# A change to a kernel

A Trainium2 kernel in raw Bass. Each change is traced through the code before it is run; then its result is given, and at the end why.

## The inputs

From the reference program:

~~~python
kernel_name = 'mk_adaln_d1_jaxref_r4_969ac7'
_drawn_inputs = setup_inputs
def setup_inputs(seed: int=0):
    np.random.seed(seed)
    _w = jnp.asarray
    def _L0_attn_setup():
        import jax, jax.numpy as jnp
        import numpy as np
        HIDDEN = 512
        NUM_HEADS = 16
        HEAD_DIM = HIDDEN // NUM_HEADS
        RANK = 64
        BATCH = 1
        SEQ = 512
        key = jax.random.key(seed)
        k1, k2, k3, k4, k5 = jax.random.split(key, 5)
        s_in = 0.02
        return {'hidden_states': jax.random.normal(k1, (BATCH, SEQ, HIDDEN), jnp.float32), 'Wq': jax.random.normal(k2, (RANK, HIDDEN), jnp.float32) * s_in, 'Wk': jax.random.normal(k3, (RANK, HIDDEN), jnp.float32) * s_in, 'Wv': jax.random.normal(k4, (HIDDEN, HIDDEN), jnp.float32) * s_in, 'Wo': jax.random.normal(k5, (HIDDEN, HIDDEN), jnp.float32) * s_in}
    _L0_attn_in = _L0_attn_setup()
    def _L0_ffn_setup():
        import math
        import jax, jax.numpy as jnp
        import numpy as np
        DIM = 512
        RANK = 8
        B, T = (4, 1024)
        def _orthogonal(key, n):
            a = jax.random.normal(key, (n, n), dtype=jnp.float32)
            q, r = jnp.linalg.qr(a)
            q = q * jnp.sign(jnp.diagonal(r))[None, :]
            return q
        key = jax.random.key(seed)
        kx, kf = jax.random.split(key)
        x = jax.random.normal(kx, (B, T, DIM), dtype=jnp.float32)
        fkeys = jax.random.split(kf, RANK)
        factors = jnp.stack([_orthogonal(fkeys[r], DIM) * (r + 1) ** (-0.5) for r in range(RANK)])
        bias = jnp.zeros((DIM,), dtype=jnp.float32)
        return {'x': x, 'factors': factors, 'bias': bias}
    _L0_ffn_in = _L0_ffn_setup()
    _L0_c = _w((lambda *s: np.random.randn(*s).astype(np.float32) * 0.05)(4, 512))
    _L0_wmod = _w((lambda *s: np.random.randn(*s).astype(np.float32) * 0.05)(512, 6 * 512) * 512 ** (-0.5))
    _d = {'L0_attn_hidden_states': _L0_attn_in['hidden_states'], 'L0_attn_Wq': _L0_attn_in['Wq'], 'L0_attn_Wk': _L0_attn_in['Wk'], 'L0_attn_Wv': _L0_attn_in['Wv'], 'L0_attn_Wo': _L0_attn_in['Wo'], 'L0_ffn_factors': _L0_ffn_in['factors'], 'L0_ffn_bias': _L0_ffn_in['bias'], 'L0_c': _L0_c, 'L0_wmod': _L0_wmod}
    _x0 = _d['L0_attn_hidden_states']
    _d['L0_attn_hidden_states'] = jax.random.normal(jax.random.fold_in(jax.random.key(seed), 1), (4, 1024, 512), dtype=_x0.dtype)
    del _x0
    return _d
def setup_inputs(seed=0):
    import zlib
    import numpy as np
    out = dict(_drawn_inputs(seed))
    spreads = {'L0_ffn_bias': (0.0, 0.877)}
    factors = {'L0_attn_Wq': 7.96, 'L0_attn_Wk': 7.449, 'L0_attn_Wv': 7.243, 'L0_attn_Wo': 7.234}
    for name, (base, spread) in spreads.items():
        noise = np.random.default_rng([zlib.crc32(name.encode()), seed]).standard_normal(out[name].shape)
        drawn = base * np.exp(spread * noise) if base else spread * noise
        out[name] = jnp.asarray(drawn.astype(out[name].dtype))
    for name, factor in factors.items():
        out[name] = (out[name] * factor).astype(out[name].dtype)
    return out
~~~

## The kernel

This version passes the check below. Parts that the changes do not touch are left out, as marked.

~~~python
from contextlib import ExitStack
import concourse.bass as bass
from concourse import mybir
F32 = mybir.dt.float32
F32R = mybir.dt.float32r
ACT = mybir.ActivationFunctionType
ALU = mybir.AluOpType
AX_X = mybir.AxisListType.X
P = 128
EPS = 1e-5
GATE_STEPS = 4
GATE_FLOOR = 0.25
SA, CA, GA, SB, CB, GB = range(6)
def adaln_block(nc, x, wqk_t, wv, wo_t, factors, bias, c_t, wmod, out):
    tokens, D = x.shape
    B = c_t.shape[1] // (D // P)
    C = D // P
    TB = tokens // B // P
    T = tokens // P
    PAIRS, PB = T // 2, TB // 2
    KEYS = TB * P
    R = wqk_t.shape[1] // 2
    NF = factors.shape[0]
    HALF = TB // 2
    FSCALE = 1.0 / float(NF) ** 0.5
# ... lines 26 to 28 left out
    gate_rows = nc.dram_tensor("gate_rows", [2, B, D], F32, kind="Internal").ap()
    with ExitStack() as ctx:
        def sb(name, shape, dt=F32, stack=ctx):
            return stack.enter_context(nc.sbuf_tensor(name, shape, dt))
        def bank(name, columns=D):
            return ctx.enter_context(nc.psum_tensor(name, [P, columns], F32))
        def sem(name):
            return ctx.enter_context(nc.semaphore(name))
        ident = sb("ident", [P, P])
        c_sb = sb("c_sb", [P, C, B])
        silu_den = sb("silu_den", [P, C, B])
        silu_c = sb("silu_c", [P, C, B])
        mod_t = sb("mod_t", [P, B, 4, C])
        stats1 = sb("stats1", [P, 2, 6])
        stats2 = sb("stats2", [P, 2, 6])
        mv1 = sb("mv1", [P, 2, 2])
        mv2 = sb("mv2", [P, 2, 2])
        ve1 = sb("ve1", [P, 2])
        ve2 = sb("ve2", [P, 2])
# ... lines 48 to 55 left out
        bias_bc = sb("bias_bc", [P, D])
# ... lines 57 to 67 left out
        gates = sb("gates", [P, 2, B, D])
        mod_rows = gates[0:B].rearrange("b a c d -> b (a c) d")
# ... lines 70 to 74 left out
            wmod_1 = sb("wmod_1", [P, C, 2 * D], F32, setup)
            wmod_2 = sb("wmod_2", [P, C, 2 * D], F32, setup)
            wqk_raw = sb("wqk_raw", [P, C, 2 * R], F32, setup)
            wv_raw = sb("wv_raw", [P, C, D], F32, setup)
            wo_raw = sb("wo_raw", [P, C, D], F32, setup)
        with ExitStack() as setup:
            sb("under_sum", [P, 3 * TB + C, D], F32, setup)
            f_sum = sb("f_sum", [P, C, D], F32, setup)
        wmod_sb = [wmod_0, wmod_1, wmod_2]
        x_ring = sb("x_ring", [P, 2 * TB, D])
        v_hi = sb("v_hi", [P, 2 * TB, D], F32R)
        v_lo = sb("v_lo", [P, 2 * TB, D], F32R)
        wv_parts = [v[:, 0:C, :] for v in (v_hi, v_lo)]
        wo_parts = [v[:, C:2 * C, :] for v in (v_hi, v_lo)]
        pt_hi = sb("pt_hi", [P, TB, P], F32R)
        pt_lo = sb("pt_lo", [P, TB, P], F32R)
# ... lines 91 to 94 left out
        ffn = sb("ffn", [P, D])
        f_hi = sb("f_hi", [P, C, D], F32R)
        f_lo = sb("f_lo", [P, C, D], F32R)
        probs = sb("probs", [P, KEYS])
# ... lines 99 to 103 left out
        ps_v = bank("ps_v")
        ps_o = bank("ps_o")
        ps_y = bank("ps_y")
        ps_qk = bank("ps_qk")
        mod_banks = [ps_s[:, 0:D], ps_s[:, D:], ps_o[:], ps_y[:], ps_o[:], ps_y[:]]
        row_of = [0, 1, 2, 4, 5, 6]
# ... lines 110 to 117 left out
        wmod_loaded = [[sem(f"wmod_loaded{i}_{k}") for k in range(C)] for i in range(3)]
# ... lines 119 to 125 left out
        gate_stored = [sem("ga_stored"), sem("gb_stored")]
        gate_loaded = [sem("ga_loaded"), sem("gb_loaded")]
        consts_set = sem("consts_set")
        ident_set = sem("ident_set")
        silu_exp, silu_steps = sem("silu_exp"), sem("silu_steps")
        weights_hi_done, weights_lo_done = sem("weights_hi_done"), sem("weights_lo_done")
        mod_acc = sem("mod_acc")
        rows_done = sem("rows_done")
        mod_tps = sem("mod_tps")
        mod_t_done = sem("mod_t_done")
        wvo_acc, wvo_hi_done, wvo_lo_done = sem("wvo_acc"), sem("wvo_hi_done"), sem("wvo_lo_done")
        wqk_hi_done, wqk_lo_done = sem("wqk_hi_done"), sem("wqk_lo_done")
        f_hi_done, f_lo_done = sem("f_hi_done"), sem("f_lo_done")
# ... lines 139 to 155 left out
        y_acc, ffn_done, gated_done, y_done = sem("y_acc"), sem("ffn_done"), sem("gated_done"), sem("y_done")
        def wait(eng, semaphore, value):
            if not isinstance(value, int) or value > 0:
                eng.wait_ge(semaphore, value)
        def wait_alone(eng, passed, semaphore, value):
            eng.wait_ge(semaphore, value)
            eng.sem_inc(passed, 1)
        def batch_of(pair):
            return (pair >> 2) & (B - 1)
        def full(ap):
            return ap.bitcast(F32)
        block = ctx.enter_context(nc.Block())
        @block.sync
        def _(sp):
            def load_x(pair):
                if not isinstance(pair, int) or pair > 0:
                    wait_alone(sp, sp_passed, x_loaded, pair * 16)
                slot = (pair & (2 * PB - 1)) * 2
                sp.dma_start(x_ring[:, bass.ds(slot, 2), :], x_pairs[pair]).then_inc(x_loaded, 16)
            def store_pair(pair):
# ... lines 176 to 178 left out
                slot = (pair & (2 * PB - 1)) * 2
                sp.dma_start(out_pairs[pair], x_ring[:, bass.ds(slot, 2), :]).then_inc(y_stored, 16)
            def load_rows(to, source, k, loaded):
                sp.dma_start(to[:, k, :], source[P * k:P * (k + 1), :]).then_inc(loaded[k], 16)
            def load_wmod(i):
                for k in range(C):
                    load_rows(wmod_sb[i], wmod[:, 2 * D * i:2 * D * (i + 1)], k, wmod_loaded[i])
            def spread_gate(i, vector):
                sp.dma_start(gate_rows[i], mod_rows[:, row_of[vector], :]).then_inc(gate_stored[i], 16)
                sp.wait_ge(gate_stored[i], 16)
                sp.dma_start(gates[:, i].rearrange("p b d -> p (b d)"), gate_rows[i].rearrange(
                    "b d -> (b d)").partition_broadcast(P)).then_inc(gate_loaded[i], 16)
            def load_v_and_o(k):
                load_rows(wv_raw, wv, k, wv_loaded)
                load_rows(wo_raw, wo_t, k, wo_loaded)
            sp.dma_start(c_sb[:].rearrange("p c b -> p (c b)"), c_t).then_inc(c_loaded, 16)
            load_wmod(0)
            load_v_and_o(0)
            load_x(0)
            for k in range(1, C):
                load_v_and_o(k)
            sp.dma_start(wqk_raw[:], wqk_t.rearrange("(c p) n -> p c n", p=P)).then_inc(wqk_loaded, 16)
            load_x(1)
            load_wmod(1)
            load_x(2)
            load_x(3)
            sp.wait_ge(mod_acc, CA + 1)
            sp.dma_start(f_sum[:], factors[0].rearrange("(c p) n -> p c n", p=P)).then_inc(f0_loaded, 16)
            load_wmod(2)
            load_x(4)
            sp.wait_ge(rows_done, 2 + GATE_STEPS)
            sp.wait_ge(mod_tps, 1)
            spread_gate(0, GA)
            load_x(5)
            sp.dma_start(bias_bc[:], bias.partition_broadcast(P)).then_inc(bias_loaded, 16)
            load_x(6)
            load_x(7)
            sp.wait_ge(rows_done, 4 + 2 * GATE_STEPS)
            sp.wait_ge(mod_tps, 2)
            spread_gate(1, GB)
            def turn_over(pair):
                store_pair(pair)
                wait_alone(sp, sp_passed, y_stored, pair * 16 + 16)
                load_x(pair + 2 * PB)
            turn_over(0)
# ... lines 224 to 227 left out
            last = PAIRS - 1
            sp.wait_ge(y_done, T - 1)
            sp.dma_start(out_pairs[last][:, 0], x_ring[:, 2 * TB - 2, :]).then_inc(last_stored, 16)
            for half in range(2):
                sp.wait_ge(last_steps, 3 * half + 3)
                sp.dma_start(out_pairs[last][:, 1, column_halves[half]],
                             x_ring[:, 2 * TB - 1, column_halves[half]]).then_inc(last_stored, 16)
            sp.wait_ge(y_stored, last * 16)
            sp.wait_ge(last_stored, 48)
        @block.tensor
        def _(pe):
            def three(acc, a, b, first, last):
                (a_hi, a_lo), (b_hi, b_lo) = a, b
                nc.tensor.matmul(acc, a_hi, b_lo, start=first, stop=False)
                nc.tensor.matmul(acc, a_lo, b_hi, start=False, stop=False)
                return nc.tensor.matmul(acc, a_hi, b_hi, start=False, stop=last)
            def transposes(acc, source, n, base=0):
                for i in range(n):
                    last = nc.tensor.transpose(acc[:, P * i:P * (i + 1)],
                                               source[:, P * (base + i):P * (base + i + 1)], ident[:])
                return last
            def modulations(vectors):
                for k in range(C):
                    for v in vectors:
                        pe.wait_ge(wmod_loaded[v // 2][k], 16)
                        last = nc.tensor.matmul(mod_banks[v][0:B, :], silu_c[:, k, :],
                                                wmod_sb[v // 2][:, k, D * (v % 2):D * (v % 2 + 1)],
                                                start=(k == 0), stop=(k == C - 1))
                        if k == C - 1:
                            last.then_inc(mod_acc, 1)
            def modulation_columns(n, vectors):
                for i, v in enumerate(vectors):
                    for k in range(C):
                        at = (i * C + k) * B
                        last = nc.tensor.transpose(mod_t_banks[n][:, at:at + B], mod_rows[:, row_of[v], P * k:P * (k + 1)],
                                                   ident[0:B, 0:B])
                last.then_inc(mod_tps, 1)
            def transpose_x(q):
                pe.wait_ge(xn_done, q + 1)
                wait(pe, h_f_done, q)
                transposes(ps_t[1], xn, C).then_inc(xt_ps, 1)
            def project_values(q, u, acc=ps_v, banks=1):
                pe.wait_ge(h_lo_done, q + 1)
                wait(pe, v_lo_done, q + 1 - banks)
                for k in range(C):
                    if isinstance(q, int) and q == 0:
                        pe.wait_ge(wvo_lo_done, k + 1)
                    h = [part[:, k, P * u:P * (u + 1)] for part in (h_hi, h_lo)]
                    last = three(acc[:], h, (wvo_hi[:, k, :], wvo_lo[:, k, :]), k == 0, k == C - 1)
                last.then_inc(v_acc, 1)
            def project_qk(pair):
                wait(pe, qk_lo_done, pair)
                for k in range(C):
                    last = three(ps_qk[:, 0:2 * P], (wqk_hi[:, k, :], wqk_lo[:, k, :]),
                                 (h_hi[:, k, :], h_lo[:, k, :]), k == 0, k == C - 1)
                last.then_inc(qk_acc, 1)
            def scores(t, u, pair):
                pe.wait_ge(qs_hi_done, pair + 1)
# ... lines 286 to 304 left out
            def transpose_h2(t):
                pe.wait_ge(x2n_done, t + 1)
                pe.wait_ge(pt_lo_done, 2 * t + 3)
                transposes(ps_t[0], x2n, C).then_inc(h2_ps, 1)
# ... lines 309 to 329 left out
            def prep_pair(pair, aside=None):
                for u in range(2):
                    if u:
                        pe.wait_ge(h_lo_done, 2 * pair + 2)
                        project_qk(pair)
                    transpose_x(2 * pair + u + 1)
                    if u and aside is not None:
                        aside()
                    project_values(2 * pair + u, u, prologue_v[u], 2)
            def step(g, u, prep=True, next_x=True, following=True, older=2):
                t = 2 * g + u
                transpose_probs(t, prep)
                if older == 2:
                    feed_forward(t - 2)
                if prep:
                    if u:
                        pe.wait_ge(h_lo_done, t + TB + 1)
                        project_qk(g + PB)
                    project_values(t + TB, u)
                if following:
                    scores(t + 1, 1 - u, g + u)
                if next_x:
                    pe.wait_ge(pt_lo_done, 2 * t + 2)
                    transpose_x(t + TB + 1)
                attend(t, g, t - 1 if older else None)
            def project_weights(k):
                pe.wait_ge(weights_hi_done, 2 * k + 2)
                pe.wait_ge(weights_lo_done, 2 * k + 2)
                for m in range(C):
                    last = three(wvo_banks[m][:], [part[:, k, P * m:P * (m + 1)] for part in wv_parts],
                                 [part[:, k, :] for part in wo_parts], k == 0, k == C - 1)
                    if k == C - 1:
                        last.then_inc(wvo_acc, 1)
            def modulate_and_score():
                pe.wait_ge(rows_done, 3 + GATE_STEPS)
                modulations((CB, GB))
                scores(0, 0, 0)
                pe.wait_ge(rows_done, 4 + GATE_STEPS)
                modulation_columns(1, (SB, CB))
            pe.wait_ge(silu_steps, 3)
            modulations((SA, CA))
            project_weights(0)
            pe.wait_ge(ident_set, 2)
            transpose_x(0)
            pe.wait_ge(rows_done, 2)
            modulation_columns(0, (SA, CA))
            for k in range(1, C):
                project_weights(k)
            pe.wait_ge(wqk_lo_done, 1)
            prep_pair(0)
            modulations((GA, SB))
            with pe.Fori(1, PB - 1) as pair:
                prep_pair(pair)
            prep_pair(PB - 1, modulate_and_score)
            pe.wait_ge(v_lo_done, TB - 1)
            pe.wait_ge(mod_t_done, 4)
            step(0, 0, older=0)
            step(0, 1, older=1)
            pe.wait_ge(rows_done, 4 + 2 * GATE_STEPS)
            with pe.Fori(1, PAIRS - PB - 1) as g:
                for u in range(2):
                    step(g, u)
            step(PAIRS - PB - 1, 0)
            step(PAIRS - PB - 1, 1, next_x=False)
            with pe.Fori(PAIRS - PB, PAIRS - 1) as g:
# ... lines 395 to 405 left out
            for half, bank_ in enumerate(last_banks):
                for k in range(C):
                    if half == 0:
                        pe.wait_ge(h2_lo_done, T + k)
                    last = three(bank_[:, 0:D // 2], (h2_hi[:, k, :], h2_lo[:, k, :]),
                                 [part[:, k, column_halves[half]] for part in (f_hi, f_lo)], k == 0, k == C - 1)
                last.then_inc(y_acc, 1)
        @block.scalar
        def _(act):
            def rounded(to, source):
                return nc.scalar.activation(to, source, ACT.Identity)
# ... lines 417 to 421 left out
            def normalize_x(q, u):
                act.wait_ge(nmr1_done, q + 1)
                wait(act, xt_ps, q)
                nc.scalar.activation(xn[:], x_ring[:, q & (2 * TB - 1), :], ACT.Identity,
                                     scale=rstd1[:, u:u + 1], bias=nmr1[:, u:u + 1]).then_inc(xn_done, 1)
            def modulate_x(q, b):
                act.wait_ge(xt_ps, q + 1)
                wait(act, h_lo_done, q)
                modulate(h_f, ps_t[1], b, 0).then_inc(h_f_done, 1)
            def values(q, acc=ps_v):
                act.wait_ge(v_acc, q + 1)
                rounded(v_hi[:, q & (2 * TB - 1), :], acc[:]).then_inc(v_hi_done, 1)
            def qk(pair):
                act.wait_ge(qk_acc, pair + 1)
                rounded(qk_hi[:, pair & (PB - 1), :], ps_qk[:, 0:2 * P]).then_inc(qk_hi_done, 1)
                rounded(k_both[0:R, pair & (2 * PB - 1), :], ps_qk[R:2 * R, 0:2 * P]).then_inc(k_hi_done, 1)
# ... lines 438 to 466 left out
            def step(g, u, prep=True, next_x=True, next_norm=True, following=True, older=2, last_pair=False,
                     aside=None):
                t = 2 * g + u
                probs_parts(t)
                if aside is not None:
                    aside()
                if prep and u:
                    qk(g + PB)
                if older:
                    normalize_x1(t - 1, 1 - u)
                if prep:
                    values(t + TB)
                if next_x:
                    modulate_x(t + TB + 1, batch_of(g + u + PB))
                if following:
                    exponentials(t + 1, 1 - u)
                    if u == 0 and not last_pair:
                        pair_q(g + 1)
                if older:
                    modulate_x1(t - 1, batch_of(g - 1 + u))
                if next_norm:
                    normalize_x(t + TB + 2, u)
            def weight_parts(k):
                act.wait_ge(wv_loaded[k], 16)
                rounded(wv_parts[0][:, k, :], wv_raw[:, k, :]).then_inc(weights_hi_done, 1)
                act.wait_ge(wo_loaded[k], 16)
                rounded(wo_parts[0][:, k, :], wo_raw[:, k, :]).then_inc(weights_hi_done, 1)
            def prep_pair(pair, first_scores=False):
                for u in range(2):
                    q = 2 * pair + u
                    if u:
                        qk(pair)
                        if first_scores:
                            pair_q(0)
                    modulate_x(q + 1, batch_of(pair + u))
                    normalize_x(q + 2, u)
                    if u and first_scores:
                        exponentials(0, 0)
                    values(q, prologue_v[u])
            act.wait_ge(c_loaded, 16)
            nc.scalar.activation(silu_den[:], c_sb[:], ACT.Exp, scale=-1.0).then_inc(silu_exp, 1)
            weight_parts(0)
# ... lines 509 to 511 left out
            weight_parts(3)
            act.wait_ge(mod_t_done, 2)
            modulate_x(0, 0)
            normalize_x(1, 1)
            act.wait_ge(wqk_loaded, 16)
            rounded(wqk_hi[:], wqk_raw[:]).then_inc(wqk_hi_done, 1)
            for m in range(C):
                act.wait_ge(wvo_acc, m + 1)
                rounded(wvo_hi[:, m, :], wvo_banks[m][:]).then_inc(wvo_hi_done, 1)
            prep_pair(0)
            with act.Fori(1, PB - 1) as pair:
                prep_pair(pair)
            prep_pair(PB - 1, first_scores=True)
            step(0, 0, older=0, aside=factor_parts)
            act.wait_ge(mod_t_done, 4)
            step(0, 1, older=1)
            with act.Fori(1, PAIRS - PB - 1) as g:
                for u in range(2):
                    step(g, u)
            step(PAIRS - PB - 1, 0, next_norm=False)
            step(PAIRS - PB - 1, 1, next_x=False, next_norm=False)
            with act.Fori(PAIRS - PB, PAIRS - 1) as g:
# ... lines 534 to 537 left out
            normalize_x1(T - 1, 1)
            act.wait_ge(h2_ps, T)
            act.wait_ge(h2_lo_done, T - 1)
            for k in range(C):
                nc.scalar.activation(h2_f[:, k, :], ps_t[0][:, P * k:P * (k + 1)], ACT.Identity,
# ... lines 543 to 545 left out
        def _(dve):
            def rest(to, whole, hi):
                return nc.vector.tensor_tensor(to, whole, full(hi), ALU.subtract)
            def x_stats(q, u):
                nc.vector.bn_stats(stats1[:, u, :], x_ring[:, q & (2 * TB - 1), :]).then_inc(stats1_done, 1)
                wait_alone(dve, dve_passed, stats1_done, q + 1)
                nc.vector.bn_aggr(mv1[:, u, :], stats1[:, u, :]).then_inc(mv1_done, 1)
            def h_parts(q, pair, u):
                dve.wait_ge(h_f_done, q + 1)
                wait(dve, qk_acc, pair)
                here = slice(P * u, P * (u + 1))
                nc.vector.tensor_copy(h_hi[:, :, here], h_f[:]).then_inc(h_hi_done, 1)
                dve.wait_ge(h_hi_done, q + 1)
                rest(h_lo[:, :, here], h_f[:], h_hi[:, :, here]).then_inc(h_lo_done, 1)
            def values(q, acc=ps_v):
                dve.wait_ge(v_hi_done, q + 1)
                slot = q & (2 * TB - 1)
                rest(v_lo[:, slot, :], acc[:], v_hi[:, slot, :]).then_inc(v_lo_done, 1)
            def qk(pair):
                dve.wait_ge(qk_hi_done, pair + 1)
                slot = pair & (PB - 1)
                dve.wait_ge(k_hi_done, pair + 1)
                rest(qk_lo[:, slot, :], ps_qk[:, 0:2 * P], qk_hi[:, slot, :]).then_inc(qk_lo_done, 1)
                dve.wait_ge(qk_lo_done, pair + 1)
                nc.vector.tensor_copy(k_both[R:2 * R, pair & (2 * PB - 1), :],
                                      full(qk_lo[R:2 * R, slot, :])).then_inc(k_lo_done, 1)
# ... lines 572 to 586 left out
            def h2_parts(t, chunks=slice(0, C), done=0, to=h2_parts_of[0]):
                hi, lo = [part[:, chunks, :] for part in to]
                source = h2_f[:, chunks, :]
                dve.wait_ge(h2_f_done, t + done + 1)
                nc.vector.tensor_copy(hi, source).then_inc(h2_hi_done, 1)
                dve.wait_ge(h2_hi_done, t + done + 1)
                rest(lo, source, hi).then_inc(h2_lo_done, 1)
            def add_attention(t, u, b):
                dve.wait_ge(exp_done, t + 1)
                nc.vector.reciprocal(rden[:, u:u + 1], rowsum[:, u:u + 1]).then_inc(rden_done, 1)
                dve.wait_ge(o_acc, t + 1)
                dve.wait_ge(rden_done, t + 1)
                nc.vector.scalar_tensor_tensor(out=attn[:], in0=ps_o[:], scalar=rden[:, u:u + 1],
                                               in1=gates[:, 0, b, :], op0=ALU.mult,
                                               op1=ALU.mult).then_inc(attn_done, 1)
                dve.wait_ge(attn_done, t + 1)
                tile = x_ring[:, t & (2 * TB - 1), :]
                nc.vector.tensor_tensor(tile, attn[:], tile, ALU.add).then_inc(x1_done, 1)
            def x1_stats(t, u):
                tile = x_ring[:, t & (2 * TB - 1), :]
                wait_alone(dve, dve_passed, x1_done, t + 1)
                nc.vector.bn_stats(stats2[:, u, :], tile).then_inc(stats2_done, 1)
                wait_alone(dve, dve_passed, stats2_done, t + 1)
                nc.vector.bn_aggr(mv2[:, u, :], stats2[:, u, :]).then_inc(mv2_done, 1)
            def factor_rests():
                for k in range(C):
                    dve.wait_ge(f_hi_done, k + 1)
                    rest(f_lo[:, k, :], f_sum[:, k, :], f_hi[:, k, :]).then_inc(f_lo_done, 1)
            def ffn_out(t, acc=ps_y):
                dve.wait_ge(y_acc, t + 1)
                wait(dve, y_done, t)
                nc.vector.scalar_tensor_tensor(out=ffn[:], in0=acc[:], scalar=FSCALE, in1=bias_bc[:],
                                               op0=ALU.mult, op1=ALU.add).then_inc(ffn_done, 1)
            def step(g, u, prep=True, next_x=True, next_norm=True, following=True, older=2, last_pair=False,
                     aside=None):
                t = 2 * g + u
                probs_rest(t, 0)
                if older:
                    x1_stats(t - 1, 1 - u)
                probs_rest(t, 1)
                if older == 2:
                    ffn_out(t - 2)
                if aside is not None:
                    aside()
                if prep:
                    if u:
                        qk(g + PB)
                    values(t + TB)
                if following:
                    row_max(t + 1, 1 - u)
                    if u == 0 and not last_pair:
                        pair_q(g + 1)
                if next_norm:
                    if u == 0:
                        wait_alone(dve, dve_passed, x_loaded, 16 * (g + PB + 2))
                    x_stats(t + TB + 2, u)
                if next_x:
                    h_parts(t + TB + 1, g + u + PB, 1 - u)
                if older:
                    h2_parts(t - 1)
                add_attention(t, u, batch_of(g))
            def weight_rests(k):
                for i, (parts, raw) in enumerate(((wv_parts, wv_raw), (wo_parts, wo_raw))):
                    dve.wait_ge(weights_hi_done, 2 * k + i + 1)
                    rest(parts[1][:, k, :], raw[:, k, :], parts[0][:, k, :]).then_inc(weights_lo_done, 1)
            def prep_pair(pair, aside=None):
                for u in range(2):
                    q = 2 * pair + u
                    if u:
                        qk(pair)
                        if aside is not None:
                            pair_q(0)
                    h_parts(q + 1, pair + u, 1 - u)
                    if u and aside is not None:
                        aside()
                    else:
                        if u:
                            wait_alone(dve, dve_passed, x_loaded, 16 * (pair + 3))
                        x_stats(q + 3, 1 - u)
                    values(q, prologue_v[u])
            nc.vector.memset(minus_half[:], -0.5).then_inc(consts_set, 1)
            dve.wait_ge(silu_exp, 1)
            nc.vector.tensor_scalar(silu_den[:], silu_den[:], 1.0, None, ALU.add).then_inc(silu_steps, 1)
            dve.wait_ge(silu_steps, 1)
            nc.vector.reciprocal(silu_den[:], silu_den[:]).then_inc(silu_steps, 1)
            dve.wait_ge(silu_steps, 2)
            nc.vector.tensor_tensor(silu_c[:], c_sb[:], silu_den[:], ALU.mult).then_inc(silu_steps, 1)
            rows = [0]
            def row(v):
                dve.wait_ge(mod_acc, v + 1)
                nc.vector.tensor_copy(mod_rows[:, row_of[v], :], mod_banks[v][0:B, :]).then_inc(rows_done, 1)
                rows[0] += 1
            def gate_row(v):
                dve.wait_ge(mod_acc, v + 1)
                acc, gate, sign = mod_banks[v][0:B, :], mod_rows[:, row_of[v], :], mod_rows[:, row_of[v] + 1, :]
                nc.vector.tensor_scalar(sign, acc, 0.0, 2.0, ALU.is_ge, ALU.mult).then_inc(rows_done, 1)
                dve.wait_ge(rows_done, rows[0] + 1)
                nc.vector.tensor_scalar(sign, sign, -1.0, None, ALU.add).then_inc(rows_done, 1)
                dve.wait_ge(rows_done, rows[0] + 2)
                nc.vector.tensor_tensor(gate, acc, sign, ALU.mult).then_inc(rows_done, 1)
                dve.wait_ge(rows_done, rows[0] + 3)
                nc.vector.scalar_tensor_tensor(out=gate, in0=gate, scalar=GATE_FLOOR, in1=sign,
                                               op0=ALU.max, op1=ALU.mult).then_inc(rows_done, 1)
                rows[0] += GATE_STEPS
            def columns(n):
                dve.wait_ge(mod_tps, n + 1)
                for i in range(2):
                    source = mod_t_banks[n][:, i * C * B:(i + 1) * C * B].rearrange("p (c b) -> p b c", b=B)
                    nc.vector.tensor_scalar(mod_t[:, :, 2 * n + i, :], source, float(i), None,
                                            ALU.add).then_inc(mod_t_done, 1)
            def score_and_modulate():
                row(CB)
                row_max(0, 0)
                columns(1)
                gate_row(GB)
# ... lines 702 to 710 left out
            weight_rests(3)
            dve.wait_ge(wqk_hi_done, 1)
            rest(wqk_lo[:], wqk_raw[:], wqk_hi[:]).then_inc(wqk_lo_done, 1)
            h_parts(0, 0, 0)
            dve.wait_ge(x_loaded, 32)
            x_stats(2, 0)
            for m in range(C):
                dve.wait_ge(wvo_hi_done, m + 1)
                rest(wvo_lo[:, m, :], wvo_banks[m][:], wvo_hi[:, m, :]).then_inc(wvo_lo_done, 1)
            prep_pair(0)
            gate_row(GA)
            row(SB)
            with dve.Fori(1, PB - 1) as pair:
                prep_pair(pair)
            prep_pair(PB - 1, score_and_modulate)
            dve.wait_ge(gate_loaded[0], 16)
            dve.wait_ge(bias_loaded, 16)
            step(0, 0, older=0, aside=factor_rests)
            step(0, 1, older=1)
            with dve.Fori(1, PAIRS - PB - 1) as g:
                for u in range(2):
                    step(g, u)
            step(PAIRS - PB - 1, 0, next_norm=False)
            step(PAIRS - PB - 1, 1, next_x=False, next_norm=False)
            with dve.Fori(PAIRS - PB, PAIRS - 1) as g:
# ... lines 736 to 739 left out
            x1_stats(T - 2, 0)
            probs_rest(T - 1, 1)
            h2_parts(T - 2, to=h2_parts_of[1])
            add_attention(T - 1, 1, B - 1)
            x1_stats(T - 1, 1)
            ffn_out(T - 3)
            ffn_out(T - 2, ps_v)
            for k in range(C):
                h2_parts(T - 1, slice(k, k + 1), k)
            for half, columns_ in enumerate(column_halves):
                y, tile = attn[:, columns_], x_ring[:, 2 * TB - 1, columns_]
                dve.wait_ge(y_acc, T + half)
                nc.vector.scalar_tensor_tensor(out=y, in0=last_banks[half][:, 0:D // 2], scalar=FSCALE,
                                               in1=bias_bc[:, columns_], op0=ALU.mult,
                                               op1=ALU.add).then_inc(last_steps, 1)
                dve.wait_ge(last_steps, 3 * half + 1)
                nc.vector.tensor_tensor(y, y, gates[:, 1, B - 1, columns_], ALU.mult).then_inc(last_steps, 1)
                dve.wait_ge(last_steps, 3 * half + 2)
                nc.vector.tensor_tensor(tile, y, tile, ALU.add).then_inc(last_steps, 1)
        @block.gpsimd
        def _(pool):
            def inverse_std(count, u, mv, ve, rstd, nmr, mv_done, ve_done, rstd_done, nmr_done):
                wait_alone(pool, pool_passed, mv_done, count)
                one = slice(u, u + 1)
                nc.gpsimd.tensor_scalar(ve[:, one], mv[:, u, 1:2], EPS, None, ALU.add).then_inc(ve_done, 1)
                pool.wait_ge(ve_done, count)
                nc.gpsimd.tensor_tensor(rstd[:, one], ve[:, one], minus_half[:], ALU.pow).then_inc(rstd_done, 1)
                wait_alone(pool, pool_passed, rstd_done, count)
                nc.gpsimd.tensor_scalar(nmr[:, one], mv[:, u, 0:1], rstd[:, one], -1.0,
                                        ALU.mult, ALU.mult).then_inc(nmr_done, 1)
            def of_x(q, u):
                inverse_std(q + 1, u, mv1, ve1, rstd1, nmr1, mv1_done, ve1_done, rstd1_done, nmr1_done)
            def of_x1(t, u):
                inverse_std(t + 1, u, mv2, ve2, rstd2, nmr2, mv2_done, ve2_done, rstd2_done, nmr2_done)
            def result(t, b):
                wait_alone(pool, pool_passed, ffn_done, t + 1)
                nc.gpsimd.tensor_tensor(ffn[:], ffn[:], gates[:, 1, b, :], ALU.mult).then_inc(gated_done, 1)
                wait_alone(pool, pool_passed, gated_done, t + 1)
                tile = x_ring[:, t & (2 * TB - 1), :]
                nc.gpsimd.tensor_tensor(tile, ffn[:], tile, ALU.add).then_inc(y_done, 1)
            def step(g, u, next_norm=True):
                t = 2 * g + u
                result(t - 2, batch_of(g - 1))
                if next_norm:
                    of_x(t + TB + 2, u)
                of_x1(t, u)
            nc.gpsimd.memset(ident[:], 0.0).then_inc(ident_set, 1)
            pool.wait_ge(ident_set, 1)
            nc.gpsimd.affine_select(out=ident[:], in_=ident[:], compare_op=ALU.not_equal, fill=1.0, base=0,
                                    pattern=[[-1, P]], channel_multiplier=1).then_inc(ident_set, 1)
            pool.wait_ge(consts_set, 1)
            of_x(0, 0)
            of_x(1, 1)
            def add_factor(i):
                for half in range(2):
                    if i == 1:
                        pool.wait_ge(f0_loaded, 16)
                    wait(pool, f_added[half], 16 * (i - 1))
                    rows = slice(D // 2 * half, D // 2 * (half + 1))
                    nc.gpsimd.dma_start(f_sum[:, C // 2 * half:C // 2 * (half + 1), :],
                                        factors[i][rows, :].rearrange("(c p) n -> p c n", p=P),
                                        accum_op=ALU.add).then_inc(f_added[half], 16)
            for q in range(2, TB + 2):
                of_x(q, q % 2)
                if q > 2:
                    add_factor(q - 2)
            of_x(TB + 2, 0)
            of_x1(0, 0)
            of_x(TB + 3, 1)
            of_x1(1, 1)
            pool.wait_ge(gate_loaded[1], 16)
            with pool.Fori(1, PAIRS - PB - 1) as g:
                for u in range(2):
                    step(g, u)
            with pool.Fori(PAIRS - PB - 1, PAIRS - 1) as g:
                for u in range(2):
                    step(g, u, next_norm=False)
            step(PAIRS - 1, 0, next_norm=False)
            of_x1(T - 1, 1)
            result(T - 3, B - 1)
            result(T - 2, B - 1)
_NAMES = ["x", "wqk_t", "wv", "wo_t", "factors", "bias", "c_t", "wmod"]
def kernel(L0_attn_hidden_states, L0_attn_Wq, L0_attn_Wk, L0_attn_Wv, L0_attn_Wo, L0_ffn_factors,
           L0_ffn_bias, L0_c, L0_wmod):
    import numpy as np
    import concourse.bacc as bacc
    from concourse.bass_utils import run_bass_kernel_spmd
# ... lines 827 to 841 left out
    for name, a in zip(_NAMES, laid_out):
        arrays[f"in_{name}"] = np.ascontiguousarray(a)
        args.append(nc.dram_tensor(f"in_{name}", a.shape, mybir.dt.from_np(a.dtype), kind="ExternalInput").ap())
    args.append(nc.dram_tensor("result", (batch * seq, dim), F32, kind="ExternalOutput").ap())
# ... lines 846 to 849 left out
~~~

## The check

Each version is built for the chip and then run in the instruction-level simulator with its race detector on. The run must end, and the outputs must be finite and agree with the reference within bounds. A version can fail by a data race, a semaphore race, a deadlock, NaN or inf, wrong values, a read of memory that it has not written, or a refusal by the build. The simulator fills memory that was never written with NaN and refuses most reads of bytes that still belong to an earlier tile.

## Change 1, to the kernel above

~~~diff
--- before.py
+++ after.py
@@ -8,9 +8,10 @@
 AX_X = mybir.AxisListType.X
 P = 128
 EPS = 1e-5
-GATE_STEPS = 4
 GATE_FLOOR = 0.25
 SA, CA, GA, SB, CB, GB = range(6)
+LO_ROW = 32
+ROWS_DONE = [1, 2, 8, 10, 12, 18]
 def adaln_block(nc, x, wqk_t, wv, wo_t, factors, bias, c_t, wmod, out):
     tokens, D = x.shape
     B = c_t.shape[1] // (D // P)
@@ -38,6 +39,8 @@
         c_sb = sb("c_sb", [P, C, B])
         silu_den = sb("silu_den", [P, C, B])
         silu_c = sb("silu_c", [P, C, B])
+        silu_parts = sb("silu_parts", [P, C, LO_ROW + B], F32R)
+        no_parts = sb("no_parts", [P, C, LO_ROW + B])
         mod_t = sb("mod_t", [P, B, 4, C])
         stats1 = sb("stats1", [P, 2, 6])
         stats2 = sb("stats2", [P, 2, 6])
@@ -78,9 +81,16 @@
             wv_raw = sb("wv_raw", [P, C, D], F32, setup)
             wo_raw = sb("wo_raw", [P, C, D], F32, setup)
         with ExitStack() as setup:
-            sb("under_sum", [P, 3 * TB + C, D], F32, setup)
+            sb("under_parts", [P, TB, D], F32, setup)
+            w_parts = [sb("w_part_0", [P, C, D], F32R, setup), sb("w_part_1", [P, C, D], F32R, setup)]
+            sb("under_more", [P, TB, D], F32, setup)
+            w_parts += [sb("w_part_2", [P, C, D], F32R, setup), sb("w_part_3", [P, C, D], F32R, setup)]
+            sb("under_last", [P, TB, D], F32, setup)
+            w_parts += [sb("w_part_4", [P, C, D], F32R, setup)]
             f_sum = sb("f_sum", [P, C, D], F32, setup)
         wmod_sb = [wmod_0, wmod_1, wmod_2]
+        w_hi = {GA: w_parts[0], SB: w_parts[1], CB: w_parts[4], GB: w_parts[1]}
+        w_lo = {GA: w_parts[2], SB: w_parts[3], CB: w_parts[2], GB: w_parts[3]}
         x_ring = sb("x_ring", [P, 2 * TB, D])
         v_hi = sb("v_hi", [P, 2 * TB, D], F32R)
         v_lo = sb("v_lo", [P, 2 * TB, D], F32R)
@@ -129,6 +139,8 @@
         ident_set = sem("ident_set")
         silu_exp, silu_steps = sem("silu_exp"), sem("silu_steps")
         weights_hi_done, weights_lo_done = sem("weights_hi_done"), sem("weights_lo_done")
+        w_hi_done = [None, sem("w_hi_done1"), sem("w_hi_done2")]
+        w_lo_done = [None, sem("w_lo_done1"), sem("w_lo_done2")]
         mod_acc = sem("mod_acc")
         rows_done = sem("rows_done")
         mod_tps = sem("mod_tps")
@@ -202,18 +214,20 @@
             load_wmod(1)
             load_x(2)
             load_x(3)
-            sp.wait_ge(mod_acc, CA + 1)
+            load_wmod(2)
+            sp.wait_ge(w_lo_done[1], 2 * C)
             sp.dma_start(f_sum[:], factors[0].rearrange("(c p) n -> p c n", p=P)).then_inc(f0_loaded, 16)
-            load_wmod(2)
+            sp.wait_ge(mod_acc, SB + 1)
             load_x(4)
-            sp.wait_ge(rows_done, 2 + GATE_STEPS)
+            load_x(5)
+            sp.wait_ge(rows_done, ROWS_DONE[GA])
             sp.wait_ge(mod_tps, 1)
             spread_gate(0, GA)
-            load_x(5)
             sp.dma_start(bias_bc[:], bias.partition_broadcast(P)).then_inc(bias_loaded, 16)
+            sp.wait_ge(mod_acc, GB + 1)
             load_x(6)
             load_x(7)
-            sp.wait_ge(rows_done, 4 + 2 * GATE_STEPS)
+            sp.wait_ge(rows_done, ROWS_DONE[GB])
             sp.wait_ge(mod_tps, 2)
             spread_gate(1, GB)
             def turn_over(pair):
@@ -255,6 +269,16 @@
                                                 start=(k == 0), stop=(k == C - 1))
                         if k == C - 1:
                             last.then_inc(mod_acc, 1)
+            def modulations_by_parts(vectors):
+                pe.wait_ge(silu_steps, 6)
+                pe.wait_ge(w_lo_done[vectors[0] // 2], 2 * C)
+                for v in vectors:
+                    for k in range(C):
+                        for part in (w_lo[v], w_hi[v]):
+                            last = nc.tensor.matmul(mod_banks[v][0:LO_ROW + B, :], silu_parts[:, k, :], part[:, k, :],
+                                                    start=(k == 0 and part is w_lo[v]),
+                                                    stop=(k == C - 1 and part is w_hi[v]))
+                    last.then_inc(mod_acc, 1)
             def modulation_columns(n, vectors):
                 for i, v in enumerate(vectors):
                     for k in range(C):
@@ -361,10 +385,10 @@
                     if k == C - 1:
                         last.then_inc(wvo_acc, 1)
             def modulate_and_score():
-                pe.wait_ge(rows_done, 3 + GATE_STEPS)
-                modulations((CB, GB))
+                pe.wait_ge(rows_done, ROWS_DONE[SB])
+                modulations_by_parts((CB, GB))
                 scores(0, 0, 0)
-                pe.wait_ge(rows_done, 4 + GATE_STEPS)
+                pe.wait_ge(rows_done, ROWS_DONE[CB])
                 modulation_columns(1, (SB, CB))
             pe.wait_ge(silu_steps, 3)
             modulations((SA, CA))
@@ -377,7 +401,7 @@
                 project_weights(k)
             pe.wait_ge(wqk_lo_done, 1)
             prep_pair(0)
-            modulations((GA, SB))
+            modulations_by_parts((GA, SB))
             with pe.Fori(1, PB - 1) as pair:
                 prep_pair(pair)
             prep_pair(PB - 1, modulate_and_score)
@@ -385,7 +409,7 @@
             pe.wait_ge(mod_t_done, 4)
             step(0, 0, older=0)
             step(0, 1, older=1)
-            pe.wait_ge(rows_done, 4 + 2 * GATE_STEPS)
+            pe.wait_ge(rows_done, ROWS_DONE[GB])
             with pe.Fori(1, PAIRS - PB - 1) as g:
                 for u in range(2):
                     step(g, u)
@@ -491,9 +515,14 @@
                 rounded(wv_parts[0][:, k, :], wv_raw[:, k, :]).then_inc(weights_hi_done, 1)
                 act.wait_ge(wo_loaded[k], 16)
                 rounded(wo_parts[0][:, k, :], wo_raw[:, k, :]).then_inc(weights_hi_done, 1)
-            def prep_pair(pair, first_scores=False):
+            def wmod_parts(v, k):
+                source = wmod_sb[v // 2][:, k, D * (v % 2):D * (v % 2 + 1)]
+                rounded(w_hi[v][:, k, :], source).then_inc(w_hi_done[v // 2], 1)
+            def prep_pair(pair, first_scores=False, parts=False):
                 for u in range(2):
                     q = 2 * pair + u
+                    if parts:
+                        wmod_parts(GB, 2 * pair + u - 2)
                     if u:
                         qk(pair)
                         if first_scores:
@@ -515,16 +544,24 @@
             normalize_x(1, 1)
             act.wait_ge(wqk_loaded, 16)
             rounded(wqk_hi[:], wqk_raw[:]).then_inc(wqk_hi_done, 1)
+            for k in range(C):
+                act.wait_ge(wmod_loaded[1][k], 16)
+                wmod_parts(GA, k)
+                wmod_parts(SB, k)
             for m in range(C):
                 act.wait_ge(wvo_acc, m + 1)
                 rounded(wvo_hi[:, m, :], wvo_banks[m][:]).then_inc(wvo_hi_done, 1)
             prep_pair(0)
+            for k in range(C):
+                act.wait_ge(wmod_loaded[2][k], 16)
+                wmod_parts(CB, k)
+            act.wait_ge(mod_acc, SB + 1)
             with act.Fori(1, PB - 1) as pair:
-                prep_pair(pair)
+                prep_pair(pair, parts=True)
             prep_pair(PB - 1, first_scores=True)
-            step(0, 0, older=0, aside=factor_parts)
+            step(0, 0, older=0)
             act.wait_ge(mod_t_done, 4)
-            step(0, 1, older=1)
+            step(0, 1, older=1, aside=factor_parts)
             with act.Fori(1, PAIRS - PB - 1) as g:
                 for u in range(2):
                     step(g, u)
@@ -612,10 +649,11 @@
                 for k in range(C):
                     dve.wait_ge(f_hi_done, k + 1)
                     rest(f_lo[:, k, :], f_sum[:, k, :], f_hi[:, k, :]).then_inc(f_lo_done, 1)
-            def ffn_out(t, acc=ps_y):
+            def ffn_out(t, acc=ps_y, to=ffn):
                 dve.wait_ge(y_acc, t + 1)
-                wait(dve, y_done, t)
-                nc.vector.scalar_tensor_tensor(out=ffn[:], in0=acc[:], scalar=FSCALE, in1=bias_bc[:],
+                if to is ffn:
+                    wait(dve, y_done, t)
+                nc.vector.scalar_tensor_tensor(out=to[:, 0:D], in0=acc[:], scalar=FSCALE, in1=bias_bc[:],
                                                op0=ALU.mult, op1=ALU.add).then_inc(ffn_done, 1)
             def step(g, u, prep=True, next_x=True, next_norm=True, following=True, older=2, last_pair=False,
                      aside=None):
@@ -665,29 +703,46 @@
                         x_stats(q + 3, 1 - u)
                     values(q, prologue_v[u])
             nc.vector.memset(minus_half[:], -0.5).then_inc(consts_set, 1)
+            nc.vector.memset(no_parts[:], 0.0).then_inc(consts_set, 1)
             dve.wait_ge(silu_exp, 1)
             nc.vector.tensor_scalar(silu_den[:], silu_den[:], 1.0, None, ALU.add).then_inc(silu_steps, 1)
             dve.wait_ge(silu_steps, 1)
             nc.vector.reciprocal(silu_den[:], silu_den[:]).then_inc(silu_steps, 1)
             dve.wait_ge(silu_steps, 2)
             nc.vector.tensor_tensor(silu_c[:], c_sb[:], silu_den[:], ALU.mult).then_inc(silu_steps, 1)
+            dve.wait_ge(consts_set, 2)
+            nc.vector.tensor_copy(silu_parts[:], no_parts[:]).then_inc(silu_steps, 1)
+            dve.wait_ge(silu_steps, 4)
+            nc.vector.tensor_copy(silu_parts[:, :, 0:B], silu_c[:]).then_inc(silu_steps, 1)
+            dve.wait_ge(silu_steps, 5)
+            rest(silu_parts[:, :, LO_ROW:], silu_c[:], silu_parts[:, :, 0:B]).then_inc(silu_steps, 1)
             rows = [0]
             def row(v):
                 dve.wait_ge(mod_acc, v + 1)
-                nc.vector.tensor_copy(mod_rows[:, row_of[v], :], mod_banks[v][0:B, :]).then_inc(rows_done, 1)
-                rows[0] += 1
+                acc, to = mod_banks[v][0:B, :], mod_rows[:, row_of[v], :]
+                if v in w_hi:
+                    low = mod_rows[:, row_of[GB] + 1, :]
+                    dve.wait_ge(rows_done, rows[0])
+                    nc.vector.tensor_copy(low, mod_banks[v][LO_ROW:LO_ROW + B, :]).then_inc(rows_done, 1)
+                    dve.wait_ge(rows_done, rows[0] + 1)
+                    nc.vector.tensor_tensor(to, acc, low, ALU.add).then_inc(rows_done, 1)
+                    rows[0] += 2
+                else:
+                    nc.vector.tensor_copy(to, acc).then_inc(rows_done, 1)
+                    rows[0] += 1
             def gate_row(v):
-                dve.wait_ge(mod_acc, v + 1)
-                acc, gate, sign = mod_banks[v][0:B, :], mod_rows[:, row_of[v], :], mod_rows[:, row_of[v] + 1, :]
-                nc.vector.tensor_scalar(sign, acc, 0.0, 2.0, ALU.is_ge, ALU.mult).then_inc(rows_done, 1)
+                row(v)
+                gate, sign = mod_rows[:, row_of[v], :], mod_rows[:, row_of[v] + 1, :]
+                dve.wait_ge(rows_done, rows[0])
+                nc.vector.tensor_scalar(sign, gate, 0.0, 2.0, ALU.is_ge, ALU.mult).then_inc(rows_done, 1)
                 dve.wait_ge(rows_done, rows[0] + 1)
                 nc.vector.tensor_scalar(sign, sign, -1.0, None, ALU.add).then_inc(rows_done, 1)
                 dve.wait_ge(rows_done, rows[0] + 2)
-                nc.vector.tensor_tensor(gate, acc, sign, ALU.mult).then_inc(rows_done, 1)
+                nc.vector.tensor_tensor(gate, gate, sign, ALU.mult).then_inc(rows_done, 1)
                 dve.wait_ge(rows_done, rows[0] + 3)
                 nc.vector.scalar_tensor_tensor(out=gate, in0=gate, scalar=GATE_FLOOR, in1=sign,
                                                op0=ALU.max, op1=ALU.mult).then_inc(rows_done, 1)
-                rows[0] += GATE_STEPS
+                rows[0] += 4
             def columns(n):
                 dve.wait_ge(mod_tps, n + 1)
                 for i in range(2):
@@ -714,6 +769,10 @@
             h_parts(0, 0, 0)
             dve.wait_ge(x_loaded, 32)
             x_stats(2, 0)
+            for v in (GA, SB):
+                dve.wait_ge(w_hi_done[1], v - GA + 3)
+                rest(w_lo[v][:, 1, :], wmod_sb[1][:, 1, D * (v % 2):D * (v % 2 + 1)],
+                     w_hi[v][:, 1, :]).then_inc(w_lo_done[1], 1)
             for m in range(C):
                 dve.wait_ge(wvo_hi_done, m + 1)
                 rest(wvo_lo[:, m, :], wvo_banks[m][:], wvo_hi[:, m, :]).then_inc(wvo_lo_done, 1)
@@ -725,8 +784,8 @@
             prep_pair(PB - 1, score_and_modulate)
             dve.wait_ge(gate_loaded[0], 16)
             dve.wait_ge(bias_loaded, 16)
-            step(0, 0, older=0, aside=factor_rests)
-            step(0, 1, older=1)
+            step(0, 0, older=0)
+            step(0, 1, older=1, aside=factor_rests)
             with dve.Fori(1, PAIRS - PB - 1) as g:
                 for u in range(2):
                     step(g, u)
@@ -743,7 +802,7 @@
             add_attention(T - 1, 1, B - 1)
             x1_stats(T - 1, 1)
             ffn_out(T - 3)
-            ffn_out(T - 2, ps_v)
+            ffn_out(T - 2, ps_v, probs)
             for k in range(C):
                 h2_parts(T - 1, slice(k, k + 1), k)
             for half, columns_ in enumerate(column_halves):
@@ -771,12 +830,12 @@
                 inverse_std(q + 1, u, mv1, ve1, rstd1, nmr1, mv1_done, ve1_done, rstd1_done, nmr1_done)
             def of_x1(t, u):
                 inverse_std(t + 1, u, mv2, ve2, rstd2, nmr2, mv2_done, ve2_done, rstd2_done, nmr2_done)
-            def result(t, b):
+            def result(t, b, ffn=ffn):
                 wait_alone(pool, pool_passed, ffn_done, t + 1)
-                nc.gpsimd.tensor_tensor(ffn[:], ffn[:], gates[:, 1, b, :], ALU.mult).then_inc(gated_done, 1)
+                nc.gpsimd.tensor_tensor(ffn[:, 0:D], ffn[:, 0:D], gates[:, 1, b, :], ALU.mult).then_inc(gated_done, 1)
                 wait_alone(pool, pool_passed, gated_done, t + 1)
                 tile = x_ring[:, t & (2 * TB - 1), :]
-                nc.gpsimd.tensor_tensor(tile, ffn[:], tile, ALU.add).then_inc(y_done, 1)
+                nc.gpsimd.tensor_tensor(tile, ffn[:, 0:D], tile, ALU.add).then_inc(y_done, 1)
             def step(g, u, next_norm=True):
                 t = 2 * g + u
                 result(t - 2, batch_of(g - 1))
@@ -799,13 +858,35 @@
                     nc.gpsimd.dma_start(f_sum[:, C // 2 * half:C // 2 * (half + 1), :],
                                         factors[i][rows, :].rearrange("(c p) n -> p c n", p=P),
                                         accum_op=ALU.add).then_inc(f_added[half], 16)
-            for q in range(2, TB + 2):
-                of_x(q, q % 2)
-                if q > 2:
-                    add_factor(q - 2)
+            def wmod_rest(v, k, count):
+                pool.wait_ge(w_hi_done[v // 2], count)
+                nc.gpsimd.tensor_tensor(w_lo[v][:, k, :], wmod_sb[v // 2][:, k, D * (v % 2):D * (v % 2 + 1)],
+                                        full(w_hi[v][:, k, :]), ALU.subtract).then_inc(w_lo_done[v // 2], 1)
+            def first_rests(k):
+                wmod_rest(GA, k, 2 * k + 1)
+                wmod_rest(SB, k, 2 * k + 2)
+            first_rests(0)
+            of_x(2, 0)
+            first_rests(2)
+            first_rests(3)
+            of_x(3, 1)
+            add_factor(1)
+            pool.wait_ge(mod_acc, SB + 1)
+            for k in range(C):
+                of_x(4 + k, k % 2)
+                wmod_rest(CB, k, k + 1)
+                wmod_rest(GB, k, C + k + 1)
+            of_x(TB, 0)
+            add_factor(2)
+            of_x(TB + 1, 1)
+            add_factor(3)
+            add_factor(4)
             of_x(TB + 2, 0)
+            add_factor(5)
             of_x1(0, 0)
+            add_factor(6)
             of_x(TB + 3, 1)
+            add_factor(7)
             of_x1(1, 1)
             pool.wait_ge(gate_loaded[1], 16)
             with pool.Fori(1, PAIRS - PB - 1) as g:
@@ -817,7 +898,7 @@
             step(PAIRS - 1, 0, next_norm=False)
             of_x1(T - 1, 1)
             result(T - 3, B - 1)
-            result(T - 2, B - 1)
+            result(T - 2, B - 1, probs)
 _NAMES = ["x", "wqk_t", "wv", "wo_t", "factors", "bias", "c_t", "wmod"]
 def kernel(L0_attn_hidden_states, L0_attn_Wq, L0_attn_Wk, L0_attn_Wv, L0_attn_Wo, L0_ffn_factors,
            L0_ffn_bias, L0_c, L0_wmod):
~~~

### Trace

1. The diff, hunk by hunk.
 - Constants: `GATE_STEPS` goes; `LO_ROW = 32` and `ROWS_DONE = [1, 2, 8, 10, 12, 18]` come.
 - SBUF: `silu_parts` and `no_parts` [128, 4, 36] are added. Five `w_parts` are laid under later buffers, and `f_sum` moves.
 - Semaphores: `w_hi_done[1..2]`, `w_lo_done[1..2]`.
 - SP: `load_wmod(2)` moves earlier; `f_sum` waits on `w_lo_done[1]`; the x loads wait on `mod_acc`.
 - PE: `modulations_by_parts` for GA, SB, CB, GB, into `ps_o` and `ps_y`, 36 partitions.
 - ACT: `wmod_parts`; `factor_parts` moves from `step(0, 0)` to `step(0, 1)`.
 - DVE: silu parts, two-step `row`, `gate_row` from SBUF, k=1 rests; `factor_rests` moves to `step(0, 1)`; the last `ffn_out` goes to `probs`.
 - Pool: `wmod_rest`, a new order of `of_x` and `add_factor`, and `result` with a buffer argument.

2. Sizes: D=512, B=4, C=4, TB=8, T=32, PAIRS=16, PB=4, NF=8. SBUF growth is 2 × 576 bytes; the total cannot be formed from the printed lines.

3. `ROWS_DONE`: SA adds 1, CA 1 (total 2), GA 2+4 (8), SB 2 (10), CB 2 (12), GB 6 (18). The table agrees with `rows[0] += 2` and `rows[0] += 4`.

4. Layout in units of [D] rows from the shared base. `x_ring` is 0–15, `v_hi` 16–31, `v_lo` 32–47. Hence `w_part_0` = x_ring 8–11, `w_part_1` = x_ring 12–15, `w_part_2` = v_hi 8–11, `w_part_3` = v_hi 12–15, `w_part_4` = v_lo 8–11, `f_sum` = v_lo 12–15.
 - Is x_ring 8–11 overwritten too soon? `load_x(4)` and `load_x(5)` follow `sp.wait_ge(mod_acc, SB + 1)`, after the GA and SB matmuls. The rests that read `w_hi[GA]` ended before those matmuls, by `pe.wait_ge(w_lo_done[vectors[0] // 2], 2 * C)`.
 - x_ring 12–15 holds `w_hi[SB]`, then `w_hi[GB]`. ACT waits `mod_acc, SB + 1` before GB, and SP waits `GB + 1` before `load_x(6)`. These close.
 - v_hi 8 is first written by `values(8)`, behind a `v_acc` from a PE matmul issued after CB and GB. The Trainium skill says matmuls complete in program order, so that is ordered.

5. Does the early `load_wmod(2)` overwrite `wmod_0`? The allocation of `wmod_0` is left out. `wmod_2` sits between `wmod_1` and `wqk_raw` on one stack, and both of those were already loaded without a wait on `mod_acc`. An eight-row `wmod_0` avoiding both could meet `wmod_2` only by coinciding with it exactly. Nothing printed suggests that.

6. Counts. `w_hi_done[1]`: ACT issues GA0, SB0, GA1, SB1 and so on, giving 1 to 8. DVE waits 3 and 4 for k=1; Pool waits 2k+1 and 2k+2. `w_lo_done[1]` gets 6 from Pool and 2 from DVE, and both waits ask for all 8. `w_hi_done[2]`: CB gives 1–4, GB gives 5–8. With `Fori(1, 3)`, `2 * pair + u - 2` gives k = 0, 1, 2, 3, and Pool waits `C + k + 1`. All agree.

7. `silu_parts`: zeroed from `no_parts` after `consts_set, 2`, filled at step 5, remainder at step 6; PE waits 6. Stationary [128, 36], moving [128, 512], both F32R. Output partitions 0–35 lie in two quadrants, whose bits the first `start` clears per the Trainium skill. DVE reads partitions 32–35 of PSUM into row 7 on partitions 0–3, then adds with one PSUM input, the most a VectorE instruction may take. Row 7 is reused after `dve.wait_ge(rows_done, rows[0])`. Legal.

8. `gate_row`: the sign row (3 for GA, 7 for GB) is written after the sum is complete, and each in-place step waits for its predecessor. `spread_gate(0)` overwrites rows 0–3 after `ROWS_DONE[GA]`; row 7 is outside them. Closed.

9. Prologue progress. DVE needs x pair 4 in `prep_pair(2)` (wait 80). SP loads it after `mod_acc` 4, which needs PE after `prep_pair(0)`, which needs `w_lo_done[1]` = 8, hence Pool `first_rests(3)`. Pool reaches that after `of_x(2, 0)`, whose `x_stats(2, 0)` is already issued. `of_x(4..7)` need `x_stats(4..7)`, issued through `prep_pair(2)` at u=0. No cycle here.

10. Now the factor adds. Pool's tail is `add_factor(4)`, `of_x(TB + 2, 0)`, `add_factor(5)`, `of_x1(0, 0)`, `add_factor(6)`, `of_x(TB + 3, 1)`, `add_factor(7)`. What does `of_x(11, 1)` wait for? `inverse_std` starts with `wait_alone(pool, pool_passed, mv_done, count)`, count = 12 on `mv1_done`. The twelfth increment comes from `x_stats(11, ...)`.

11. Where is `x_stats(11)` issued? Prologue: `prep_pair(3)` does `x_stats(9, 1)` at u=0, then its aside in place of `x_stats` at u=1. `step(0, 0)` does `x_stats(10, 0)`, since t+TB+2 = 10. `step(0, 1)` does `x_stats(11, 1)`. In the body of DVE `step`, `aside()` stands before `if next_norm:`. So in `step(0, 1, older=1, aside=factor_rests)` the factor rests precede `x_stats(11, 1)`.

12. What does `factor_rests` wait for? `dve.wait_ge(f_hi_done, k + 1)`, for k=0 first. `f_hi` comes from ACT's `factor_parts`, now in ACT's `step(0, 1)`. Its body is left out. It rounds `f_sum`, which is whole only after the seventh accumulating DMA on each half. All chunks lie in one half or the other, and each half receives its last add in `add_factor(7)`. A correct read must therefore wait for `add_factor(7)`; no other printed wait orders those DMAs with it.

13. The cycle: DVE in `factor_rests` waits for ACT's `factor_parts`; that waits for the adds of `add_factor(7)`; Pool has not issued them, since its queue stands at `of_x(11, 1)` waiting for `mv1_done` 12; that increment is behind `factor_rests` on DVE. Can Pool pass it? The wait is on Pool's in-order stream. Can DVE have run `x_stats(11)` earlier? Step 11 shows it is issued nowhere else. The previous version broke no such rule: `add_factor(7)` followed `of_x(9, 1)`, whose statistics were in the prologue.

14. Could `of_x1(0, 0)` block earlier? It needs `mv2_done` 1 from `x1_stats(0, 0)` in `step(0, 1)`, before the aside, so Pool gets past it and reaches `of_x(11, 1)`.

15. The end: `ffn_out(T - 2, ps_v, probs)` writes `probs` 0:512 without the `y_done` wait, and `result(T - 2, B - 1, probs)` waits `ffn_done`. `probs` was last used for tile 31, whose transposes precede the `add_attention(T - 1)` already passed on DVE. This is reached only after step 13's point.

16. Weighing: data placement and counts of the split modulations close. The DVE, ACT and Pool cycle of step 13 is independent of timing and is met in `step(0, 1)`. The one unseen line, the wait in `factor_parts`, would have to omit the last add for the cycle to vanish, which would then be a read of `f_sum` before it is whole. The forecast is a hang.

Verdict before the run: it deadlocks (chance of passing: 4 in 100).

### Result

The version deadlocked.

~~~text
DeadlockException: Deadlock detected!
simulate(): machine quiescent with 9 timeline(s) still parked — deadlock:
  Core 0: ACT waits for PL, PL waits for DVE, DVE waits for ACT.
  The program has branches, so an instruction said to be still to come may never run.
  Core 0: ACT is stuck at I-2127 (EventSemaphore, just before kernel.py:440): f_added0 (Sem124) is 96 and must be >= 112. PL I-3898 (DMACopy, kernel.py:858) would add 16, but comes 5 instructions after I-3890, where PL is stuck.
  Core 0: PL is stuck at I-3890 (EventSemaphore, just before kernel.py:823): mv1_done (Sem159) is 11 and must be >= 12. DVE I-3180 (BNStatsAggregate, kernel.py:589) would add 1, but comes 11 instructions after I-3161, where DVE is stuck; 2 more instructions would add to it.
  Core 0: DVE is stuck at I-3161 (TensorTensor, kernel.py:585): f_hi_done (Sem153) is 0 and must be >= 1. ACT I-2128 (Activation, kernel.py:440) would add 1, but comes 1 instruction after I-2127, where ACT is stuck; 3 more instructions would add to it.
  Core 0: PE is stuck at I-682 (EventSemaphore, just before kernel.py:260): x2n_done (Sem193) is 0 and must be >= 1. ACT I-2136 (Activation, kernel.py:480) would add 1, but comes 7 instructions after I-2127, where ACT is stuck; 9 more instructions would add to it.
  Core 0: SP is stuck at I-112 (EventSemaphore, just before kernel.py:192): y_done (Se
~~~

## Trying a fix

Step 13 found this cycle: ACT lacks `f_added0` 112 (has 96), Pool lacks `mv1_done` 12 (has 11), DVE lacks `f_hi_done` 1. The repair must issue `add_factor(7)` ahead of `of_x(TB + 3, 1)`; swapping them keeps the moved asides. The SP line is cut.

~~~diff
--- before.py
+++ after.py
@@ -886,6 +886,6 @@
             of_x1(0, 0)
             add_factor(6)
+            add_factor(7)
             of_x(TB + 3, 1)
-            add_factor(7)
             of_x1(1, 1)
             pool.wait_ge(gate_loaded[1], 16)
~~~

The last adds now wait only for `f_added` 96, after `of_x1(0, 0)`, whose statistics DVE issues before its aside. ACT can then round, DVE can take the rests and issue `x_stats(11, 1)`, and Pool can follow. No count or buffer changes. What remains is a fault behind the hang: the main loop, the reuse of `probs` at the end, or the accuracy of the split modulations. The printed lines show none, so a pass is likely. Chance of passing: 87 in 100.

The patched version passed the check.

The run confirms that the swap cures the ring: the last adds are issued before Pool waits for the twelfth statistics, and the moved asides stay. It was run in the simulator only, not on a chip. Moving DVE's `aside()` behind `x_stats` alone would not do, since `qk(g + PB)` waits there for ACT. The word "must" in the try is too strong: by the printed lines, moving ACT's `aside()` to the end of its `step` as well would also let `x_stats(11, 1)` be issued first, though this was not run.

## Why change 1 failed

The deciding rule comes from the code and the message: a wait cannot be met by an increment queued behind the wait's own consequence. In the first kernel `add_factor(7)` followed `of_x(9, 1)`, whose statistics the prologue issues, so no factor rest stood between Pool and its last adds.

A chip would hang too (not run), since the semaphore waits are in the program and the Trainium skill's page on hangs names unsatisfiable waits as a cause.

The trace in hindsight. Steps 10 to 13 decided it, and they hold. Step 12 rested on the left-out body of `factor_parts` and inferred its wait, which the message settles. Step 14 is borne out by the count of 96, which shows that Pool got past `of_x1(0, 0)` and issued `add_factor(6)`. Step 5 leaned on the unprinted place of `wmod_0`, and step 15 on left-out uses of `probs`. The patched version keeps both, and its simulator run raises no objection there. Step 2 left the space total open, and the build produced a program.

To carry over. When work is interleaved into another engine's queue and its consumer is moved to a later step, list every wait ahead of the last producer and check that none needs an increment issued after that consumer.
